# A change to a kernel

A Trainium2 kernel in raw Bass. Each change is traced through the code before it is run; then its result is given, and at the end why.

## The inputs

From the reference program:

~~~python
kernel_name = 'mk_adj_resnorm_d2_adj_r2_12ec9a'
~~~

The reference program's inputs, by name, type and shape:

~~~text
x: float32 [4096, 128]
adj: float32 [4096, 4096]
L0_gnn_gcn_w: float32 [128, 128]
L0_gnn_gcn_b: float32 [128]
L0_gnn_ln_g: float32 [128]
L0_gnn_ln_b: float32 [128]
L0_gnn_w_in: float32 [128, 512]
L0_gnn_conv_w: float32 [256, 4]
L0_gnn_conv_b: float32 [256]
L0_gnn_w_xp: float32 [256, 40]
L0_gnn_w_dt: float32 [8, 256]
L0_gnn_b_dt: float32 [256]
L0_gnn_A_log: float32 [256, 16]
L0_gnn_D_skip: float32 [256]
L0_gnn_w_out: float32 [256, 128]
L1_gnn_x2: float32 [4096, 128]
L1_gnn_eps1: float32 [1]
L1_gnn_eps2: float32 [1]
L1_gnn_W1: float32 [3, 128, 128]
L1_gnn_b1: float32 [3, 128]
L1_gnn_W2: float32 [3, 128, 128]
L1_gnn_b2: float32 [3, 128]
L1_gnn_Wm: float32 [128, 256]
L1_gnn_bm: float32 [128]
~~~

## The kernel

This version passes the check below. Parts that the changes do not touch are left out, as marked.

~~~python
import concourse.bass as bass
from concourse import mybir
from contextlib import ExitStack
F32 = mybir.dt.float32
ALU = mybir.AluOpType
ACT = mybir.ActivationFunctionType
P = 128
N = 4096
D = 128
T = 512
NC = N // T
JT = T // P
G = 2
Q = 32
S = 16
R = 8
KC = 4
HALO = KC - 1
L = 3
NBLK = N // T
RING = 4
SLOTS = 4
SLOTS_C = 3
AHEAD = 2
KEEP = 5
EPS = 1e-5
PIECES = 2
STAGES = 4
MOVES_0 = 2
WARM, WARM_W = 2, 256
LOG_EXP = "natural_log_exp_and_others"
ROW_B = 16
ROW_DT = (0, 64)
XP = 64
XP_ROWS = 16 + 2 * S
PACK = {}
_at = 0
for _n, _w in (("gcn_w", D), ("w_in", 4 * P), ("w_xp", G * (R + 2 * S)), ("w_out", G * D),
               ("W1", L * D), ("W2", L * D), ("Wm", 2 * D),
               ("ln_g", 1), ("ln_b", 1), ("conv_w", G * KC), ("conv_b", G),
               ("D_skip", G), ("A_log", G * S), ("b1", L), ("b2", L)):
    PACK[_n] = (_at, _at + _w)
    _at += _w
PACK_W = _at
def row(what, n, columns):
    return [(what, n, m) for m in columns]
ALL = range(NBLK)
ONE, X, X2, X1, DOUBLE = ("x", "x2"), ("x",), ("x2",), ("x1",), ("x2", "x1")
def mixed(*lists):
    return [b for q in range(max(len(p) for p in lists)) for p in lists for b in p[q:q + 1]]
RAMP = row(X, 0, ALL)
FILL_BLOCKS = row(X, 1, ALL)
FILL = {"gcn": 12, "in_x": 7, "x_proj": 3, "dt": 10}
CHUNK_BLOCKS = [
    [(("x2", "x"), 2, 0)] + row(ONE, 2, ALL[1:]) + row(ONE, 3, ALL[:2]),
    row(ONE, 3, ALL[2:]) + row(ONE, 4, ALL[:4]),
    row(ONE, 4, ALL[4:]) + row(X, 5, ALL[:6]) + row(X1, 2, (0, 1)) + row(X, 5, (6, 7)) + row(X1, 3, (0, 1))
    + row(X, 6, (0,)),
    row(X, 6, (1,)) + row(X1, 4, (0, 1)) + mixed(row(X, 6, ALL[2:]), row(X2, 0, ALL[3:])) + row(DOUBLE, 0, ALL[:3]),
    row(X, 7, (0,)) + row(DOUBLE, 1, (0, 1)) + mixed(row(X, 7, ALL[1:]), row(X2, 1, ALL[4:])) + row(DOUBLE, 1, (2, 3)),
    row(DOUBLE, 5, ALL[:4]) + row(X2, 5, (5, 6)) + row(DOUBLE, 5, (4,)) + row(X2, 5, (7,))
    + row(X1, 2, (2, 3, 4)) + row(X1, 4, (2, 3, 4)) + row(X1, 3, (2, 3, 4)),
    row(DOUBLE, 6, (0,)) + row(X1, 7, (0, 1)) + row(DOUBLE, 6, ALL[1:5]) + row(X2, 6, (6, 7)) + row(DOUBLE, 6, (5,))
    + row(X1, 0, (3, 4, 5)) + row(X1, 1, (4, 5)),
    row(X2, 7, (0, 1)) + row(DOUBLE, 7, ALL[2:6]) + row(X2, 7, (7,)) + row(DOUBLE, 7, (6,))
    + row(X1, 2, (5, 6)) + row(X1, 3, (5, 6)) + row(X1, 4, (5, 6)),
]
AFTER_BLOCKS = row(X1, 0, (6,)) + row(X1, 1, (6,)) + row(X1, 6, (6,)) + row(X1, 5, (5, 6))
TAIL_BLOCKS = [b for n in range(NC) for b in row(X1, n, (NC - 1,))]
X2_ROWS = (2, 3, 4, 0, 1, 5, 6, 7)
X1_FIRST = (0, 1, 5, 6)
SUMS = [("two", 2, (0, 1)), ("two", 3, (0, 1)),
        ("two", 4, (0, 1)), ("two", 0, (0, 1, 2)),
# ... lines 74 to 79 left out
BANK = [bank for bank, _, _ in SUMS]
LOADS = RAMP + FILL_BLOCKS
FIRST = []
for _blocks in CHUNK_BLOCKS:
    FIRST.append(len(LOADS))
    LOADS = LOADS + _blocks
AFTER_AT = len(LOADS)
LOADS = LOADS + AFTER_BLOCKS
TAIL_AT = len(LOADS)
LOADS = LOADS + TAIL_BLOCKS
assert sorted((part, n, m) for what, n, m in LOADS for part in what) == sorted(
    (part, n, m) for part in ("x", "x1", "x2") for n in range(NC) for m in range(NBLK))
def chunk_blocks(c):
    return CHUNK_BLOCKS[c]
def block_steps(blk):
    return [(part, jt) for part in blk[0] for jt in range(JT)]
def blocks_with(part, n):
    return [i for i, blk in enumerate(LOADS) if part in blk[0] and blk[1] == n]
FIRST_OF = {(part, n): blocks_with(part, n)[0] for part in ("x", "x2") for n in range(NC)}
LAST_OF = {(part, n): blocks_with(part, n)[-1] for part in ("x", "x2") for n in range(NC)}
X2_DOUBLE = [n for n in X2_ROWS if LOADS[LAST_OF["x2", n]][0] == DOUBLE]
SUM_OF = {i: next(q for q, (_, n, ms) in enumerate(SUMS) if blk[1] == n and blk[2] in ms)
          for i, blk in enumerate(LOADS) if "x1" in blk[0]}
OPENS = [min(i for i in SUM_OF if SUM_OF[i] == q) for q in range(len(SUMS))]
CLOSES = [max(i for i in SUM_OF if SUM_OF[i] == q) for q in range(len(SUMS))]
assert CLOSES == sorted(CLOSES)
def sum_before(no):
    return max([q for q in range(no) if BANK[q] == BANK[no]], default=-1)
def origin(c):
    return 4
def mlps(c):
    if c == 0:
        return []
    if c < NC - 1:
        return [(c - 1, (25, 27, 29, 31))]
    return [(6, (6, 9, 12, 15)), (7, (22, 24, 26, 28))]
def chain_steps(c):
    table = {}
    def put(unit, half, name, n):
        table.setdefault((unit, half), []).append((name, n))
    put(0, 1, "z", c)
    if c:
        put(1, 1, "out", c - 1)
    for q, halves in mlps(c):
        for l, at in enumerate(halves):
            put(at // 2, at % 2, f"mlp{l}", q)
    if c + 1 < NC:
        at = tuple(2 * origin(c) + q for q in (-2, 4, 9, 12))
        for name, q in zip(("gcn", "in_x", "x_proj", "dt"), at):
            put(q // 2, q % 2, name, c + 1)
    return table
COST = {"z": 2, "out": 2, "in_x": 2}
def spread_blocks(c):
    table = chain_steps(c)
    blocks = range(FIRST[c], FIRST[c] + len(chunk_blocks(c)))
    parts = []
    for i in blocks:
        what, _, m = LOADS[i]
        if what == ONE and m == NBLK - 2:
            parts += [(b, q) for lo in (0, JT) for b in (i, i + 1) for q in range(lo, lo + JT)]
        elif what != ONE or m < NBLK - 2:
            parts += [(i, q) for q in range(len(block_steps(LOADS[i])))]
    assert sorted(parts) == [(i, q) for i in blocks for q in range(len(block_steps(LOADS[i])))]
    fixed = [sum(COST.get(name, 1) for name, _ in table.get((u, h), ())) for u in range(S) for h in range(2)]
    share = (len(parts) + sum(fixed)) / (2 * S)
    done, at, units = 0.0, 0, []
    for slot in range(2 * S):
        done += fixed[slot]
        segment = []
        while at < len(parts) and (done + 0.5 <= share * (slot + 1) or slot == 2 * S - 1):
            i, q = parts[at]
            if segment and segment[-1][0] == i:
                segment[-1] = (i, segment[-1][1], q + 1)
            else:
                segment.append((i, q, q + 1))
            done += 1
            at += 1
        units.append(segment)
    return [[units[2 * u], units[2 * u + 1]] for u in range(S)]
BLOCKS = [spread_blocks(c) for c in range(NC)]
def unit_of(i, q):
    return next(((c, u) for c in range(NC) for u in range(S) for h in range(2)
                 for b, lo, hi in BLOCKS[c][u][h] if b == i and lo <= q < hi), None)
UNIT_OF = {i: unit_of(i, len(block_steps(LOADS[i])) - 1) for i in range(FIRST[0], FIRST[-1] + len(chunk_blocks(NC - 1)))}
def rows_complete(n, part):
    i = LAST_OF[part, n]
    return unit_of(i, block_steps(LOADS[i]).index((part, JT - 1)))
def sums_added(c, unit):
    return sum(1 for i in CLOSES if i in UNIT_OF and UNIT_OF[i] < (c, unit))
def sums_here(c, unit):
    before = (c, unit - 1) if unit else (c - 1, S - 1)
    return [no for no, i in enumerate(CLOSES) if UNIT_OF.get(i) == before]
for _no, _i in enumerate(OPENS):
    if BANK[_no] == "two" and _i in UNIT_OF:
        _c, _u = unit_of(_i, block_steps(LOADS[_i]).index(("x1", 0)))
        assert UNIT_OF[CLOSES[_no]][0] == _c and (_c, _u) >= (_c, 1)
        assert _c == NC - 1 or UNIT_OF[CLOSES[_no]][1] < origin(_c) + 2 or _u > origin(_c) + 5
def two_layer_graph_kernel(nc, blocks, x_d, x2_d, pack_d, w_dt_d, eps1_d, eps2_d, bm_d, gb_d, rows_d, out_d):
    ctx = ExitStack()
    with ctx:
        def sb(name, shape, dt=F32):
            return ctx.enter_context(nc.sbuf_tensor(name, shape, dt))
        def pb(name, shape=(P, T)):
            return ctx.enter_context(nc.psum_tensor(name, list(shape), F32))
        def sem(name):
            return ctx.enter_context(nc.semaphore(name))
        x_s = sb("x_s", [P, N // P, D])
        x2_s = sb("x2_s", [P, N // P, D])
        ring = sb("ring", [P, RING, JT, T])
# ... lines 189 to 191 left out
        dtu = sb("dtu", [P, 2, G, T])
        gate = sb("gate", [P, G, T])
        y = sb("y", [P, 2, G, T])
        bh = sb("bh", [P, 3, G, T])
        prod = sb("prod", [P, 2, G, T])
        spread = sb("spread", [P, SLOTS, T])
# ... lines 198 to 205 left out
        dbc = sb("dbc", [P, T])
        mb = sb("mb", [P, 2, T])
        x1 = sb("x1", [P, KEEP, JT, D])
# ... lines 209 to 215 left out
        A = sb("A", [P, G, S])
# ... lines 217 to 228 left out
        def w(name):
            return pack[:, PACK[name][0]:PACK[name][1]]
# ... lines 231 to 239 left out
        hr4 = hr[:, :].rearrange("p (t n) -> p t n", t=JT)
        r4 = dbc[:, :].rearrange("p (t n) -> p t n", t=JT)
        p_x = pb("p_x")
        p_x2 = pb("p_x2")
        p_two = pb("p_two")
        p_dA = [pb("p_dA0"), pb("p_dA1")]
        p_h = pb("p_h", (P, G, T))
        p_m = pb("p_m")
        p_m4 = p_m[:, :].rearrange("p (t n) -> p t n", t=JT)
        gb_tiles = gb[:, :].rearrange("p (t n) -> p t n", t=1).to_broadcast([P, JT, D])
        bm_tiles = bm[:, :].rearrange("p (t n) -> p t n", t=1).to_broadcast([P, JT, D])
        def both(row):
            return row.rearrange("p (g t) -> p g t", g=1).to_broadcast([P, G, T])
        s_pack, s_wdt, s_consts_in = sem("s_pack"), sem("s_wdt"), sem("s_consts_in")
        s_xs = [sem(f"s_xs{i}") for i in range(NBLK)]
        s_x2s = [sem(f"s_x2s{i}") for i in range(NBLK)]
        s_zero, s_A, s_idle = sem("s_zero"), sem("s_A"), sem("s_idle")
        s_wx3, s_scales, s_one_row = (sem(n) for n in ("s_wx3", "s_scales", "s_one_row"))
        s_bxzp, s_win, s_bias = (sem(n) for n in ("s_bxzp", "s_win", "s_bias"))
        s_tile = [sem(f"s_tile{i}") for i in range(PIECES * JT)]
        s_blk = [sem(f"s_blk{i}") for i in range(RING)]
        s_blk_used = sem("s_blk_used")
        s_rows, s_dA = sem("s_rows"), sem("s_dA")
        s_spread = [sem(f"s_spread{i}") for i in range(SLOTS)]
        s_spread_C = [sem(f"s_spread_C{i}") for i in range(SLOTS_C)]
        s_bmul, s_scan, s_cmul = sem("s_bmul"), sem("s_scan"), sem("s_cmul")
        s_state, s_acc = sem("s_state"), sem("s_acc")
        s_px, s_px2, s_ax, s_ax2 = (sem(n) for n in ("s_px", "s_px2", "s_ax", "s_ax2"))
        s_h0, s_gcn, s_gb, s_relu, s_hst, s_hrs, s_norm, s_turn, s_h = (sem(n) for n in (
            "s_h0", "s_gcn", "s_gb", "s_relu", "s_hst", "s_hrs", "s_norm", "s_turn", "s_h"))
        s_xc, s_halo, s_xcopy, s_xcv, s_tap, s_conv, s_u = (sem(n) for n in (
            "s_xc", "s_halo", "s_xcopy", "s_xcv", "s_tap", "s_conv", "s_u"))
        s_z, s_zcopy, s_gate = sem("s_z"), sem("s_zcopy"), sem("s_gate")
        s_dbcp, s_xpart, s_xsum, s_dbc = (sem(n) for n in ("s_dbcp", "s_xpart", "s_xsum", "s_dbc"))
        s_dtp, s_abs, s_sp, s_dtsum, s_dt, s_dtu, s_yinit = (sem(n) for n in (
            "s_dtp", "s_abs", "s_sp", "s_dtsum", "s_dt", "s_dtu", "s_yinit"))
        s_ysum, s_yg, s_o, s_r, s_stats, s_rv, s_shift, s_x1 = (sem(n) for n in (
            "s_ysum", "s_yg", "s_o", "s_r", "s_stats", "s_rv", "s_shift", "s_x1"))
        s_mm2, s_mr2, s_res0, s_res1, s_two_add = (sem(n) for n in ("s_mm2", "s_mr2", "s_res0", "s_res1", "s_two_add"))
        s_l, s_f, s_mg, s_fr, s_fst, s_fv, s_fin, s_fin_dve = (sem(n) for n in (
            "s_l", "s_f", "s_mg", "s_fr", "s_fst", "s_fv", "s_fin", "s_fin_dve"))
        s_out = [sem(f"s_out{i}") for i in range(STAGES)]
        def wait(eng, s, value):
            if value > 0:
                eng.wait_ge(s, value)
        def filled(i):
            return s_blk[i % RING], 16 * (i // RING + (i % RING >= PIECES))
        def sum_bank(no):
            return {"two": p_two, "x": p_x, "x2": p_x2}[BANK[no]]
        def stage(k):
            return dtu[:, k % STAGES // 2, k % 2, :].rearrange("p (t n) -> p t n", t=JT)
        def last_r(k):
            return prod[:, k % 4 // 2, k % 2, :].rearrange("p (t n) -> p t n", t=JT)
        def fcount(k, l):
            done = 0
            for t in range(NC + 5):
                for ll in (2, 1, 0):
                    kk = t - 1 - ll
                    if 0 <= kk < NC:
                        done += 1
                        if (kk, ll) == (k, l):
                            return done
            return 0
        def normalise(eng, k, tiles, part, s_done):
            if k >= STAGES:
                eng.wait_ge(s_out[k % STAGES], 16 * (k // STAGES))
            eng.wait_ge(s_fv, 2 * part + 2)
            for q in tiles:
                last = eng.tensor_scalar(stage(k)[:, q, :], last_r(k)[:, q, :], mv[:, k % 4, q, 0:1],
                                         rstd[:, k % 4, q:q + 1], ALU.subtract, ALU.mult)
            last.then_inc(s_done, 1)
        def end_parts(k):
            if not 0 <= k < NC:
                return []
            if k < NC - 1:
                return [(k, slice(0, JT))]
            return [(k, slice(0, JT // 2)), (k + 1, slice(JT // 2, JT))]
        def sums_of_y(i):
            return (S - 1) * (i // S) + min(i % S + 1, S - 1) if i >= 0 else 0
        def layer_bank(l):
            return (p_dA[0][:, :], p_dA[1][:, :], p_h[:, 0, :])[l]
        def merge_bank(part):
            return (p_h[:, 1, :], p_m[:, :])[part % 2].rearrange("p (t n) -> p t n", t=JT)
        block = ctx.enter_context(nc.Block())
        @block.sync
        def _(sp_):
            def load(i):
                _, n, m = LOADS[i]
                wait(sp_, s_blk_used, i - RING + 1)
                sp_.dma_start(ring[:, i % RING, :, :], blocks[n, m]).then_inc(s_blk[i % RING], 16)
            for i in range(PIECES):
                for jt in range(JT):
                    sp_.dma_start(ring[:, i, jt, :], blocks[0, i, :, jt]).then_inc(s_tile[JT * i + jt], 16)
            for k in range(PIECES, NBLK):
                load(k)
            for row in ROW_DT:
                sp_.dma_start(w_dt[row:row + R + 1, :], w_dt_d).then_inc(s_wdt, 16)
            sp_.dma_start(scale1[:, :], eps1_d).then_inc(s_consts_in, 16)
            sp_.dma_start(scale2[:, :], eps2_d).then_inc(s_consts_in, 16)
# ... lines 339 to 359 left out
        def _(pe):
            def first(i, part, jt):
                _, n, m = LOADS[i]
                bank, tiles, s_taken, taken = ((p_x, x_s, s_ax, n) if part == "x" else
                                               (p_x2, x2_s, s_ax2, X2_ROWS.index(n)))
                opens = jt == 0 and i == FIRST_OF[part, n]
                closes = jt == JT - 1 and i == LAST_OF[part, n]
                if opens:
                    wait(pe, s_taken, taken)
                if part == "x2" and jt == 0 and i < FIRST[1]:
                    pe.wait_ge(s_x2s[m], 16)
                return pe.matmul(bank[:, :], tiles[:, JT * m + jt, :], ring[:, i % RING, jt, :],
                                 start=opens, stop=closes)
            def second(i, jt, chunk, unit):
# ... lines 374 to 379 left out
                if opens:
# ... lines 381 to 385 left out
                    else:
                        pe.wait_ge(s_zcopy, G * (chunk + 1))
                        if unit > origin(chunk) and chunk + 1 < NC:
                            pe.wait_ge(s_dtu, G * (chunk + 1) + 1)
                return pe.matmul(sum_bank(no)[:, :], x1[:, m % KEEP, jt, :], ring[:, i % RING, jt, :],
                                 start=opens, stop=closes)
            def block_part(i, lo, hi, chunk=NC - 1, unit=S):
                steps = block_steps(LOADS[i])
                if lo == 0 and i >= PIECES:
                    pe.wait_ge(*filled(i))
                for q in range(lo, hi):
                    part, jt = steps[q]
                    last = second(i, jt, chunk, unit) if part == "x1" else first(i, part, jt)
                    if q == len(steps) - 1:
                        last.then_inc(s_blk_used, 1)
                    elif part in ("x", "x2") and jt == JT - 1 and i == LAST_OF[part, LOADS[i][1]]:
                        last.then_inc(s_px if part == "x" else s_px2, 1)
            def adjacency(c, unit, half):
                for i, lo, hi in BLOCKS[c][unit][half]:
                    block_part(i, lo, hi, c, unit)
            def step(name, n):
                if name == "gcn":
# ... lines 408 to 412 left out
                    for t in range(JT):
                        last = pe.matmul(p_m4[:, t, :], ax[:, n % 2, P * t:P * (t + 1)], gcn_w, start=True, stop=True)
                    last.then_inc(s_gcn, 1)
                elif name == "in_x":
                    pe.wait_ge(s_h, n + 1)
                    if n == 0:
                        pe.wait_ge(s_h0, 1)
                        pe.wait_ge(s_win, 1)
                    pe.matmul(p_m[:, :], w_in[:, 0:P], hr[:, :], start=True, stop=True).then_inc(s_xc, 1)
                    wait(pe, s_zcopy, G * n)
                    if n >= 1:
                        pe.wait_ge(s_two_add, 1 + sums_added(n - 1, origin(n - 1) + 2))
                    pe.matmul(p_two[:, :], w_in[:, P:2 * P], hr[:, :], start=True, stop=True).then_inc(s_xc, 1)
                elif name == "z":
                    pe.wait_ge(s_dtu, G * (n + 1))
                    wait(pe, s_res0, n - 1)
                    pe.matmul(p_m[:, :], w_in[:, P * G:P * (G + 1)], hr[:, :], start=True, stop=True).then_inc(s_z, 1)
                    pe.wait_ge(s_two_add, 1 + sums_added(n, 0))
                    pe.matmul(p_two[:, :], w_in[:, P * (G + 1):P * (G + 2)], hr[:, :],
                              start=True, stop=True).then_inc(s_z, 1)
                elif name == "x_proj":
                    pe.wait_ge(s_u, G * (n + 1))
# ... lines 435 to 437 left out
                elif name == "dt":
                    pe.wait_ge(s_dbc, n + 1)
                    for g, bank in ((1, p_two), (0, p_m)):
                        rows = slice(ROW_DT[g], ROW_DT[g] + R + 1)
                        pe.matmul(bank[:, :], w_dt[rows, P * g:P * (g + 1)], dbc[rows, :],
                                  start=True, stop=True).then_inc(s_dtp, 1)
                elif name == "out":
                    pe.wait_ge(s_yg, n + 1)
# ... lines 446 to 454 left out
                elif name == "mlp0":
                    pe.wait_ge(s_ax2, n + 1)
                    if n < 6:
                        pe.wait_ge(s_dtu, G * (n + 3))
                    elif n == 6:
                        pe.wait_ge(s_r, NC - 1)
                    else:
                        pe.wait_ge(s_res0, n)
                    pe.matmul(p_m[:, :], W2[:, 0, :], ax2[:, n % 2, :], start=True, stop=True).then_inc(s_mm2, 1)
                elif name in ("mlp1", "mlp2"):
                    l = int(name[3])
                    pe.wait_ge(s_mr2, L * n + l)
                    pe.matmul(p_m[:, :], W2[:, l, :], mb[:, (l - 1) % 2, :], start=True, stop=True).then_inc(s_mm2, 1)
                elif name == "mlp3":
                    pe.wait_ge(s_mr2, L * n + L)
                    for t in range(JT):
                        last = pe.matmul(p_m4[:, t, :], mb[:, 0, P * t:P * (t + 1)], Wm[:, 1, :],
                                         start=True, stop=True)
                    last.then_inc(s_mm2, 1)
            pe.wait_ge(s_idle, 1)
            for _ in range(WARM):
                pe.matmul(p_m[:, 0:WARM_W], sq[:, 0:P], sq[:, 0:WARM_W], start=True, stop=True)
            for k in range(NBLK):
                if k:
                    pe.wait_ge(s_xs[k], 16)
                if k < PIECES:
                    for jt in range(JT):
                        pe.wait_ge(s_tile[JT * k + jt], 32 if k == 0 and jt < 2 else 16)
                        block_part(k, jt, jt + 1)
                else:
                    block_part(k, 0, JT)
            pe.wait_ge(s_pack, 16)
            for q in range(2 * G):
                last = pe.matmul(p_h[:, 1, q:q + 1], w_in[:, P * q:P * (q + 1)], w("ln_b"), start=True, stop=True)
            last.then_inc(s_bxzp, 1)
            pe.wait_ge(s_wx3, 1)
            pe.wait_ge(s_wdt, 32)
            tile = 0
            for name in ("gcn", "in_x", "x_proj", "dt"):
                step(name, 0)
                for _ in range(FILL.get(name, 0)):
                    block_part(NBLK + tile // JT, tile % JT, tile % JT + 1)
                    tile += 1
            assert tile == JT * len(FILL_BLOCKS)
            for c in range(NC):
                table = chain_steps(c)
                for unit in range(S):
                    for half in range(2):
                        for name, n in table.get((unit, half), ()):
                            step(name, n)
                        adjacency(c, unit, half)
            block_part(AFTER_AT, 0, JT)
            step("out", NC - 1)
            for i in range(AFTER_AT + 1, TAIL_AT):
                block_part(i, 0, JT)
            for t in range(NC + 5):
                if t < NC:
                    block_part(TAIL_AT + t, 0, JT)
                if 0 <= t - 4 < NC:
                    k = t - 4
                    pe.wait_ge(s_f, fcount(k, 2))
                    for part, tiles in end_parts(k):
                        wait(pe, s_fr, part - 1)
                        for jt in range(JT)[tiles]:
                            last = pe.matmul(merge_bank(part)[:, jt, :], sq[:, P * jt:P * (jt + 1)], Wm[:, 0, :],
                                             start=True, stop=True)
                        last.then_inc(s_mg, 1)
                for l, src in ((2, ax[:, 1, :]), (1, hr[:, :]), (0, None)):
                    k = t - 1 - l
                    if 0 <= k < NC:
# ... lines 525 to 527 left out
                        else:
                            pe.wait_ge(s_two_add, SUM_OF[TAIL_AT + k] + 2)
                            wait(pe, s_f, fcount(k - 1, 0))
                            moving = acc2[:, T * k:T * (k + 1)]
                        pe.matmul(layer_bank(l), W1[:, l, :], moving, start=True, stop=True).then_inc(s_l, 1)
        @block.scalar
        def _(act):
            def decay(c, unit):
                i = S * c + unit
                if unit == 0:
                    act.wait_ge(s_dt, G * (c + 1))
                for g in range(G):
                    wait(act, s_scan, G * (i - 1) + g + 1)
                    act.activation(p_dA[g][:, :], dt_[:, c % 2, g, :], ACT.Exp,
                                   scale=A[:, g, unit:unit + 1]).then_inc(s_dA, 1)
            def spread_row(i):
                c, unit = i // S, i % S
                if unit == 0:
                    act.wait_ge(s_rows, 16 * (c + 1))
                wait(act, s_bmul, i - SLOTS + 1)
                act.dma_start(spread[:, i % SLOTS, :],
                              rows_d[c % 2, unit:unit + 1, :].to_broadcast([P, T])).then_inc(s_spread[i % SLOTS], 16)
            def spread_row_C(i):
                c, unit = i // S, i % S
                if unit == 0:
                    act.wait_ge(s_rows, 16 * (c + 1))
                wait(act, s_cmul, i - SLOTS_C + 1)
                act.dma_start(spread_C[:, i % SLOTS_C, :], rows_d[c % 2, S + unit:S + unit + 1, :].to_broadcast([P, T])
                              ).then_inc(s_spread_C[i % SLOTS_C], 16)
            def take_x(n):
                if LOADS[LAST_OF["x", n]][0] == ONE:
                    act.wait_ge(s_px, n - 1)
                else:
                    act.wait_ge(s_blk_used, LAST_OF["x", n] + 1)
                wait(act, s_gcn, n - 1)
                act.activation(ax[:, n % 2, :], p_x[:, :], ACT.Copy).then_inc(s_ax, 1)
            def take_x2(n):
                q = X2_ROWS.index(n)
                if LOADS[LAST_OF["x2", n]][0][-1] == "x2":
                    act.wait_ge(s_blk_used, LAST_OF["x2", n] + 1)
                else:
                    act.wait_ge(s_px2, 1 + X2_DOUBLE.index(n))
                wait(act, s_mm2, 4 * (q - 2) + 1)
                act.activation(ax2[:, q % 2, :], p_x2[:, :], ACT.Copy).then_inc(s_ax2, 1)
            def step(name, n):
                b = n % 2
                if name == "norm":
                    act.wait_ge(s_hst, 2 * n + 2)
                    act.activation(rstd[:, 2 + b, :], mv[:, 2 + b, :, 1], ACT.Ln, bias=eps_t[:, :]).then_inc(s_hrs, 1)
                    act.wait_ge(s_hrs, 4 * n + 1)
                    act.activation(rstd[:, 2 + b, :], rstd[:, 2 + b, :], ACT.Exp, scale=-0.5).then_inc(s_hrs, 1)
                    act.wait_ge(s_hrs, 4 * n + 2)
                    act.activation(nrstd_h[:, :], rstd[:, 2 + b, :], ACT.Copy, scale=-1.0).then_inc(s_hrs, 1)
                    act.wait_ge(s_hrs, 4 * n + 3)
                    for t in range(JT):
                        last = act.activation(shift_h[:, t:t + 1], mv[:, 2 + b, t, 0:1], ACT.Copy,
                                              scale=nrstd_h[:, t:t + 1])
                    last.then_inc(s_hrs, 1)
                    act.wait_ge(s_hrs, 4 * n + 4)
                    for t in range(JT):
                        last = act.activation(sq4[:, t, :], sq4[:, t, :], ACT.Identity,
                                              bias=shift_h[:, t:t + 1], scale=rstd[:, 2 + b, t:t + 1])
                    last.then_inc(s_norm, 1)
                elif name == "moves":
                    act.wait_ge(s_turn, n + 1)
                    wait(act, s_z, G * n)
                    for q in range(P // Q if n else MOVES_0):
                        for r in range(P // Q):
                            last = act.activation(hr4[Q * r:Q * (r + 1), :, Q * q:Q * (q + 1)],
                                                  turned[Q * q:Q * (q + 1), :, Q * r:Q * (r + 1)], ACT.Copy)
                    last.then_inc(s_h, 1)
                elif name == "in_x":
                    if n == 0:
# ... lines 601 to 619 left out
                elif name == "silu":
                    wait(act, s_dtu, G * n)
                    wait(act, s_yinit, G * n)
                    for g, bank in ((0, p_m), (1, p_two)):
# ... lines 624 to 630 left out
                elif name == "x_part":
                    act.wait_ge(s_dbcp, n + 1)
                    act.activation(sq[0:XP_ROWS, :], p_m[XP:XP + XP_ROWS, :], ACT.Copy).then_inc(s_xpart, 1)
                elif name == "rows":
                    act.wait_ge(s_xsum, n + 1)
                    act.dma_start(rows_d[b], dbc[ROW_B:ROW_B + 2 * S, :]).then_inc(s_rows, 16)
                    act.activation(dbc[ROW_DT[1]:ROW_DT[1] + R + 1, :], dbc[0:R + 1, :], ACT.Copy).then_inc(s_dbc, 1)
                elif name == "softplus":
                    for q, (g, bank) in enumerate(((1, p_two), (0, p_m))):
# ... lines 640 to 679 left out
            def steps_of(c):
                table = {}
                def put(unit, name, n):
                    table.setdefault(unit, []).append((name, n))
                put(0, "z", c)
                if c:
                    put(2, "x1", c - 1)
                if c == NC - 1:
                    put(2, "silu_gate", c)
                    put(2, "log_exp", c)
                for q, halves in mlps(c):
                    for l, at in enumerate(halves[:L]):
                        put(at // 2, f"mlp{l}", q)
                if c + 1 < NC:
                    o = origin(c)
                    put(o - 1, "norm", c + 1)
                    put(o, "moves", c + 1)
                    put(o + 2, "in_x", c + 1)
                    put(o + 3, "silu", c + 1)
                    put(o + 3, "silu_gate", c)
                    put(o + 3, "log_exp", c)
                    put(o + 4, "x_part", c + 1)
                    put(o + 5, "rows", c + 1)
                    put(o + 6, "softplus", c + 1)
                    put(o + 7, "dt_copy", c + 1)
                    put(o + 7, "y_init", c + 1)
                return table
# ... lines 707 to 713 left out
                elif k > 4:
                    act.wait_ge(*filled(k - 3))
                act.dma_start(x_s[:, JT * k:JT * (k + 1), :], x_d[k]).then_inc(s_xs[k], 16)
            act.dma_start(pack[:, :], pack_d).then_inc(s_pack, 16)
            act.preload_act_table_set(LOG_EXP)
            act.wait_ge(s_pack, 16)
            act.activation(A[:, :, :], w("A_log").rearrange("p (g s) -> p g s", g=G), ACT.Exp).then_inc(s_A, 1)
            act.wait_ge(s_A, 1)
            act.activation(A[:, :, :], A[:, :, :], ACT.Copy, scale=-1.0).then_inc(s_A, 1)
            take_x(0)
            for name in ("norm", "moves", "in_x", "silu", "log_exp", "x_part", "rows", "softplus", "dt_copy", "y_init"):
                step(name, 0)
                if name == "norm":
                    act.wait_ge(s_scales, 1)
                if name == "softplus":
                    for i in range(AHEAD):
                        spread_row(i)
            act.wait_ge(s_A, 2)
            for i in range(SLOTS_C):
                spread_row_C(i)
                if AHEAD + i < SLOTS:
                    spread_row(AHEAD + i)
            decay(0, 0)
            for c in range(NC):
                table = steps_of(c)
                for unit in range(S):
                    i = S * c + unit
                    if unit < S - 1:
                        decay(c, unit + 1)
                    elif c + 1 < NC:
                        decay(c + 1, 0)
                    if i + SLOTS < S * NC:
                        spread_row(i + SLOTS)
                    if i and i - 1 + SLOTS_C < S * NC:
                        spread_row_C(i - 1 + SLOTS_C)
                    if c == 0 and unit == 0:
                        take_x(1)
                    for name, n in table.get(unit, ()):
                        step(name, n)
                    for n in range(NC):
                        if n >= 2 and rows_complete(n, "x") == (c, unit):
                            take_x(n)
                        if rows_complete(n, "x2") == (c, unit):
                            take_x2(n)
            step("x1", NC - 1)
            for t in range(NC + 5):
                for l, dst in ((2, sq[:, :]), (1, ax[:, 1, :]), (0, hr[:, :])):
# ... lines 761 to 775 left out
        def _(dve):
            def scans(c, unit):
                i = S * c + unit
                dve.wait_ge(s_bmul, i + 1)
                wait(dve, s_cmul, i)
                if unit == 0:
                    wait(dve, s_yg, c)
                wait(dve, s_state, min(i, S * (NC - 1)))
                for g in range(G):
                    dve.wait_ge(s_dA, G * i + g + 1)
                    first = 0.0 if c == 0 else state[:, unit, g:g + 1]
                    dve.tensor_tensor_scan(p_h[:, g, :], p_dA[g][:, :], bh[:, i % 3, g, :], first,
                                           ALU.mult, ALU.add).then_inc(s_scan, 1)
            def times_C(c, unit):
                i = S * c + unit
# ... lines 791 to 794 left out
                if c < NC - 1:
                    dve.tensor_copy(state[:, unit, :], p_h[:, :, T - 1]).then_inc(s_state, 1)
                if unit < S - 1:
                    dve.tensor_tensor(prod[:, i % 2, :, :], p_h[:, :, :], both(spread_C[:, i % SLOTS_C, :]),
                                      ALU.mult).then_inc(s_cmul, 1)
                    return
                b = c % 2
                dve.wait_ge(s_state, min(i + 1, S * (NC - 1)))
                dve.tensor_tensor(p_h[:, :, :], p_h[:, :, :], both(spread_C[:, i % SLOTS_C, :]),
                                  ALU.mult).then_inc(s_cmul, 1)
                dve.wait_ge(s_cmul, i + 1)
                dve.wait_ge(s_acc, sums_of_y(i))
                dve.tensor_tensor(p_h[:, :, :], p_h[:, :, :], y[:, b, :, :], ALU.add).then_inc(s_ysum, 1)
                dve.wait_ge(s_ysum, c + 1)
                dve.wait_ge(s_gate, c + 1)
                dve.tensor_tensor(y[:, b, :, :], p_h[:, :, :], gate[:, :, :], ALU.mult).then_inc(s_yg, 1)
            def taps(n, g):
                bank = (p_m, p_two)[g]
                dve.wait_ge(s_xcv, G * n + g + 1)
                for k in range(KC - 1):
                    if k:
                        dve.wait_ge(s_tap, (KC - 2) * (G * n + g) + k)
                    dve.scalar_tensor_tensor(out=bank[:, :], in0=xcv[:, g, k:k + T], scalar=conv_w[:, g, k:k + 1],
                                             in1=bank[:, :], op0=ALU.mult, op1=ALU.add
                                             ).then_inc(s_tap if k < KC - 2 else s_conv, 1)
            def add_sum(no):
                n = SUMS[no][1]
                dve.wait_ge(s_blk_used, CLOSES[no] + 1)
                dve.tensor_tensor(acc2[:, T * n:T * (n + 1)], sum_bank(no)[:, :], acc2[:, T * n:T * (n + 1)],
                                  ALU.add).then_inc(s_two_add, 1)
            def statistics(src, s_st, n):
                for t in range(JT):
                    last = dve.bn_stats(bn6[:, t, :], src[:, t, :])
                last.then_inc(s_st, 1)
                dve.wait_ge(s_st, 2 * n + 1)
            def aggregate(s_st, b):
                for t in range(JT):
                    last = dve.bn_aggr(mv[:, b, t, :], bn6[:, t, :])
                return last
            def step(name, n):
                b = n % 2
                if name == "stats":
                    dve.wait_ge(s_gcn, n + 1)
                    dve.scalar_tensor_tensor(out=p_m4, in0=gb_tiles, scalar=-1.0, in1=p_m4,
                                             op0=ALU.mult, op1=ALU.max).then_inc(s_gb, 1)
                    dve.wait_ge(s_gb, n + 1)
                    dve.tensor_tensor(sq4, p_m4, gb_tiles, ALU.add).then_inc(s_relu, 1)
                    dve.wait_ge(s_relu, n + 1)
                    for t in range(JT):
                        last = dve.bn_stats(bn6[:, t, :], sq4[:, t, :])
                    last.then_inc(s_hst, 1)
                    dve.wait_ge(s_hst, 2 * n + 1)
                    for t in range(JT):
                        last = dve.bn_aggr(mv[:, 2 + b, t, :], bn6[:, t, :])
                    last.then_inc(s_hst, 1)
                elif name == "turn":
                    dve.wait_ge(s_norm, n + 1)
                    wait(dve, s_h, n)
                    dve.transpose(turned[:, :, :].rearrange("p t n -> p (t n)"), sq[:, :]).then_inc(s_turn, 1)
                elif name == "moves":
                    dve.wait_ge(s_turn, n + 1)
                    for q in range(MOVES_0, P // Q):
                        for r in range(P // Q):
                            last = dve.tensor_copy(hr4[Q * r:Q * (r + 1), :, Q * q:Q * (q + 1)],
                                                   turned[Q * q:Q * (q + 1), :, Q * r:Q * (r + 1)])
                    last.then_inc(s_h0, 1)
                elif name in ("taps0", "taps1"):
                    taps(n, int(name[4]))
                elif name == "x_sum":
# ... lines 864 to 869 left out
                    dve.scalar_tensor_tensor(out=dbc[0:XP_ROWS, :], in0=p_m[0:XP_ROWS, :], scalar=one_row[0:XP_ROWS, :],
                                             in1=sq[0:XP_ROWS, :], op0=ALU.add, op1=ALU.add).then_inc(s_xsum, 1)
                elif name == "dt_sum":
                    dve.wait_ge(s_sp, n + 1)
# ... lines 874 to 876 left out
                elif name == "dtu":
                    dve.wait_ge(s_u, G * (n + 1))
                    for q, (g, bank) in enumerate(((1, p_two), (0, p_m))):
                        dve.wait_ge(s_dt, G * n + q + 1)
                        dve.tensor_tensor(dtu[:, b, g, :], bank[:, :], u[:, g, :], ALU.mult).then_inc(s_dtu, 1)
                elif name == "out":
                    dve.wait_ge(s_o, n + 1)
# ... lines 884 to 897 left out
            def steps_of(c):
                table = {}
                def put(unit, place, name, n):
                    table.setdefault((unit, place), []).append((name, n))
                if c:
                    put(2, 0, "out", c - 1)
                for q, halves in mlps(c):
                    unit = halves[L] // 2
                    put(min(unit + 1, S - 1), int(unit == S - 1), "mlp3", q)
                if c + 1 < NC:
                    o = origin(c)
                    put(o - 1, 0, "stats", c + 1)
                    put(o, 0, "turn", c + 1)
                    put(o + 3, 0, "taps0", c + 1)
                    put(o + 3, 1, "taps1", c + 1)
                    put(o + 5, 0, "x_sum", c + 1)
                    put(o + 7, 0, "dt_sum", c + 1)
                    put(o + 7, 1, "dtu", c + 1)
                return table
            dve.memset(sq[:, :], 0.0).then_inc(s_idle, 1)
            dve.memset(eps_t[:, :], EPS)
            dve.wait_ge(s_pack, 16)
            dve.wait_ge(s_bxzp, 1)
            dve.tensor_scalar(w_in, w_in, w("ln_g"), None, ALU.mult).then_inc(s_win, 1)
            dve.tensor_copy(b_xz[:, :], p_h[:, 1, 0:2 * G]).then_inc(s_bias, 1)
            dve.wait_ge(s_bias, 1)
            for g in range(G):
                last = dve.scalar_tensor_tensor(out=b_cv[:, g:g + 1], in0=b_xz[:, g:g + 1],
                                                scalar=conv_w[:, g, HALO:KC], in1=conv_b[:, g:g + 1],
                                                op0=ALU.mult, op1=ALU.add)
            last.then_inc(s_bias, 1)
            dve.wait_ge(s_consts_in, 64)
            dve.tensor_scalar(scale1[:, :], scale1[:, :], 1.0, 1.0, ALU.add, ALU.add)
            dve.tensor_scalar(scale2[:, :], scale2[:, :], 1.0, 1.0, ALU.add, ALU.add).then_inc(s_scales, 1)
            dve.wait_ge(s_two_add, 1)
            for name in ("stats", "turn", "moves", "taps0", "taps1", "x_sum", "dt_sum", "dtu"):
                step(name, 0)
            for c in range(NC):
                table = steps_of(c)
                for unit in range(S):
                    scans(c, unit)
                    for no in sums_here(c, unit):
                        add_sum(no)
                    for name, n in table.get((unit, 0), ()):
                        step(name, n)
                    times_C(c, unit)
                    for name, n in table.get((unit, 1), ()):
                        step(name, n)
            for no in sums_here(NC, 0):
                add_sum(no)
            add_sum(SUM_OF[AFTER_AT])
            step("out", NC - 1)
            for no in range(SUM_OF[AFTER_AT + 1], SUM_OF[TAIL_AT]):
# ... lines 951 to 953 left out
            tiles = resid[:, JT * (NC - 1):JT * NC, :]
            dve.tensor_tensor(tiles, tiles, x1[:, (NC - 1) % KEEP, :, :], ALU.add).then_inc(s_res1, 1)
            for t in range(NC + 4):
                if t < NC:
# ... lines 958 to 967 left out
                        last = dve.bn_stats(bn6[:, q, :], last_r(k)[:, q, :])
                    last.then_inc(s_fst, 1)
                    dve.wait_ge(s_fst, 2 * part + 1)
                    for q in range(JT)[tiles]:
                        last = dve.bn_aggr(mv[:, k % 4, q, :], bn6[:, q, :])
                    last.then_inc(s_fst, 1)
            normalise(dve, NC - 2, range(JT), NC - 2, s_fin_dve)
            normalise(dve, NC - 1, range(JT // 2, JT), NC, s_fin_dve)
        @block.gpsimd
        def _(pool):
            def times_B(i):
                c, unit = i // S, i % S
                if unit == 0:
                    pool.wait_ge(s_dtu, G * (c + 1))
                wait(pool, s_scan, G * (i - 2))
                pool.wait_ge(s_spread[i % SLOTS], 16 * (i // SLOTS + 1))
                pool.tensor_tensor(bh[:, i % 3, :, :], both(spread[:, i % SLOTS, :]), dtu[:, c % 2, :, :],
                                   ALU.mult).then_inc(s_bmul, 1)
            def add_product(i):
                c, unit = i // S, i % S
                if unit == 0:
                    pool.wait_ge(s_yinit, G * (c + 1))
                pool.wait_ge(s_cmul, i + 1)
                wait(pool, s_acc, sums_of_y(i - 1))
                pool.tensor_tensor(y[:, c % 2, :, :], y[:, c % 2, :, :], prod[:, i % 2, :, :],
                                   ALU.add).then_inc(s_acc, 1)
            def step(name, n):
                if name == "resid":
                    pool.wait_ge(s_x1, n + 1)
                    tiles = resid[:, JT * n:JT * (n + 1), :]
                    if n in X1_FIRST:
                        pool.wait_ge(s_consts_in, 64)
                        pool.tensor_tensor(tiles, bm_tiles, x1[:, n % KEEP, :, :], ALU.add).then_inc(s_res1, 1)
                    else:
                        pool.wait_ge(s_res0, X2_ROWS.index(n) + 1)
                        pool.tensor_tensor(tiles, tiles, x1[:, n % KEEP, :, :], ALU.add).then_inc(s_res1, 1)
            pool.memset(xcv[:, :, 0:HALO], 0.0)
            pool.memset(one_row[:, :], 0.0)
            pool.memset(wx3[:, :, :], 0.0).then_inc(s_zero, 1)
            pool.wait_ge(s_zero, 1)
            pool.affine_select(out=one_row[:, :], in_=one_row[:, :], compare_op=ALU.not_equal, fill=1.0,
                               base=-R, pattern=[[0, 1]], channel_multiplier=1).then_inc(s_one_row, 1)
            pool.memset(acc2[:, :], 0.0).then_inc(s_two_add, 1)
            pool.wait_ge(s_pack, 16)
            pool.tensor_copy(wx3[:, :, 0:R], w_xp[:, :, 0:R])
            pool.tensor_copy(wx3[:, :, ROW_B:ROW_B + S], w_xp[:, :, R:R + S])
            pool.tensor_copy(wx3[:, :, ROW_B + S:ROW_B + 2 * S], w_xp[:, :, R + S:R + 2 * S]).then_inc(s_wx3, 1)
            for i in range(AHEAD):
                times_B(i)
            for c in range(NC):
                for unit in range(S):
                    i = S * c + unit
                    if unit:
                        add_product(i - 1)
                    if i + AHEAD < S * NC:
                        times_B(i + AHEAD)
                    if unit == 5 and c:
                        step("resid", c - 1)
            for k in range(NC - 2):
                normalise(pool, k, range(JT), k, s_fin)
            normalise(pool, NC - 1, range(JT // 2), NC - 1, s_fin)
def kernel(**inputs):
    import numpy as np
# ... lines 1031 to 1033 left out
    def rows(m):
        m = m.reshape(m.shape[0], -1)
        return m.reshape(-1, P, m.shape[1]).transpose(1, 0, 2).reshape(P, -1)
# ... lines 1037 to 1054 left out
    d = {k: nc.dram_tensor(k, v.shape, F32, kind="ExternalInput").ap() for k, v in arrays.items()}
    out = nc.dram_tensor("out_tiles", (NC, P, JT, D), F32, kind="ExternalOutput").ap()
    def spread(ap):
        return ap.rearrange("(a n) -> a n", a=1).to_broadcast([P, ap.shape[0]])
    rows_d = nc.dram_tensor("bc_rows", (2, 2 * S, T), F32, kind="Internal").ap()
# ... lines 1060 to 1065 left out
~~~

## The check

Each version is built for the chip and then run in the instruction-level simulator with its race detector on. The run must end, and the outputs must be finite and agree with the reference within bounds. A version can fail by a data race, a semaphore race, a deadlock, NaN or inf, wrong values, a read of memory that it has not written, or a refusal by the build. The simulator fills memory that was never written with NaN and refuses most reads of bytes that still belong to an earlier tile.

## Change 1, to the kernel above

~~~diff
--- before.py
+++ after.py
@@ -50,12 +50,11 @@
     return [b for q in range(max(len(p) for p in lists)) for p in lists for b in p[q:q + 1]]
 RAMP = row(X, 0, ALL)
 FILL_BLOCKS = row(X, 1, ALL)
-FILL = {"gcn": 12, "in_x": 7, "x_proj": 3, "dt": 10}
+FILL = {"gcn": 10, "in_x": 7, "x_proj": 3, "dt": 12}
 CHUNK_BLOCKS = [
     [(("x2", "x"), 2, 0)] + row(ONE, 2, ALL[1:]) + row(ONE, 3, ALL[:2]),
     row(ONE, 3, ALL[2:]) + row(ONE, 4, ALL[:4]),
-    row(ONE, 4, ALL[4:]) + row(X, 5, ALL[:6]) + row(X1, 2, (0, 1)) + row(X, 5, (6, 7)) + row(X1, 3, (0, 1))
-    + row(X, 6, (0,)),
+    row(ONE, 4, ALL[4:]) + row(X, 5, ALL) + row(X1, 2, (0, 1)) + row(X, 6, (0,)) + row(X1, 3, (0, 1)),
     row(X, 6, (1,)) + row(X1, 4, (0, 1)) + mixed(row(X, 6, ALL[2:]), row(X2, 0, ALL[3:])) + row(DOUBLE, 0, ALL[:3]),
     row(X, 7, (0,)) + row(DOUBLE, 1, (0, 1)) + mixed(row(X, 7, ALL[1:]), row(X2, 1, ALL[4:])) + row(DOUBLE, 1, (2, 3)),
     row(DOUBLE, 5, ALL[:4]) + row(X2, 5, (5, 6)) + row(DOUBLE, 5, (4,)) + row(X2, 5, (7,))
@@ -124,7 +123,7 @@
         for l, at in enumerate(halves):
             put(at // 2, at % 2, f"mlp{l}", q)
     if c + 1 < NC:
-        at = tuple(2 * origin(c) + q for q in (-2, 4, 9, 12))
+        at = tuple(2 * origin(c) + q for q in (-2, 4, 10, 13))
         for name, q in zip(("gcn", "in_x", "x_proj", "dt"), at):
             put(q // 2, q % 2, name, c + 1)
     return table
@@ -265,8 +264,8 @@
         s_bmul, s_scan, s_cmul = sem("s_bmul"), sem("s_scan"), sem("s_cmul")
         s_state, s_acc = sem("s_state"), sem("s_acc")
         s_px, s_px2, s_ax, s_ax2 = (sem(n) for n in ("s_px", "s_px2", "s_ax", "s_ax2"))
-        s_h0, s_gcn, s_gb, s_relu, s_hst, s_hrs, s_norm, s_turn, s_h = (sem(n) for n in (
-            "s_h0", "s_gcn", "s_gb", "s_relu", "s_hst", "s_hrs", "s_norm", "s_turn", "s_h"))
+        s_pick, s_row_0, s_h0, s_gcn, s_gb, s_relu, s_hst, s_hrs, s_norm, s_turn, s_h = (sem(n) for n in (
+            "s_pick", "s_row_0", "s_h0", "s_gcn", "s_gb", "s_relu", "s_hst", "s_hrs", "s_norm", "s_turn", "s_h"))
         s_xc, s_halo, s_xcopy, s_xcv, s_tap, s_conv, s_u = (sem(n) for n in (
             "s_xc", "s_halo", "s_xcopy", "s_xcv", "s_tap", "s_conv", "s_u"))
         s_z, s_zcopy, s_gate = sem("s_z"), sem("s_zcopy"), sem("s_gate")
@@ -316,6 +315,7 @@
             return [(k, slice(0, JT // 2)), (k + 1, slice(JT // 2, JT))]
         def sums_of_y(i):
             return (S - 1) * (i // S) + min(i % S + 1, S - 1) if i >= 0 else 0
+        pick = x1[0:XP_ROWS, 0, 0, :]
         def layer_bank(l):
             return (p_dA[0][:, :], p_dA[1][:, :], p_h[:, 0, :])[l]
         def merge_bank(part):
@@ -492,6 +492,9 @@
             tile = 0
             for name in ("gcn", "in_x", "x_proj", "dt"):
                 step(name, 0)
+                if name == "dt":
+                    pe.wait_ge(s_pick, 2)
+                    pe.matmul(p_h[:, 0, :], pick, dbc[0:XP_ROWS, :], start=True, stop=True).then_inc(s_row_0, 1)
                 for _ in range(FILL.get(name, 0)):
                     block_part(NBLK + tile // JT, tile % JT, tile % JT + 1)
                     tile += 1
@@ -545,8 +548,9 @@
                 if unit == 0:
                     act.wait_ge(s_rows, 16 * (c + 1))
                 wait(act, s_bmul, i - SLOTS + 1)
-                act.dma_start(spread[:, i % SLOTS, :],
-                              rows_d[c % 2, unit:unit + 1, :].to_broadcast([P, T])).then_inc(s_spread[i % SLOTS], 16)
+                q = (i - 1) % SLOTS
+                act.dma_start(spread[:, q, :],
+                              rows_d[c % 2, unit:unit + 1, :].to_broadcast([P, T])).then_inc(s_spread[q], 16)
             def spread_row_C(i):
                 c, unit = i // S, i % S
                 if unit == 0:
@@ -726,13 +730,13 @@
                 if name == "norm":
                     act.wait_ge(s_scales, 1)
                 if name == "softplus":
-                    for i in range(AHEAD):
+                    for i in range(1, AHEAD + 1):
                         spread_row(i)
             act.wait_ge(s_A, 2)
             for i in range(SLOTS_C):
                 spread_row_C(i)
-                if AHEAD + i < SLOTS:
-                    spread_row(AHEAD + i)
+                if AHEAD + 1 + i < SLOTS:
+                    spread_row(AHEAD + 1 + i)
             decay(0, 0)
             for c in range(NC):
                 table = steps_of(c)
@@ -932,6 +936,11 @@
             dve.wait_ge(s_two_add, 1)
             for name in ("stats", "turn", "moves", "taps0", "taps1", "x_sum", "dt_sum", "dtu"):
                 step(name, 0)
+            dve.wait_ge(s_row_0, 1)
+            dve.wait_ge(s_dtu, G)
+            for g in range(G):
+                last = dve.tensor_tensor(bh[:, 0, g, :], p_h[:, 0, :], dtu[:, 0, g, :], ALU.mult)
+            last.then_inc(s_bmul, 1)
             for c in range(NC):
                 table = steps_of(c)
                 for unit in range(S):
@@ -980,8 +989,9 @@
                 if unit == 0:
                     pool.wait_ge(s_dtu, G * (c + 1))
                 wait(pool, s_scan, G * (i - 2))
-                pool.wait_ge(s_spread[i % SLOTS], 16 * (i // SLOTS + 1))
-                pool.tensor_tensor(bh[:, i % 3, :, :], both(spread[:, i % SLOTS, :]), dtu[:, c % 2, :, :],
+                q = (i - 1) % SLOTS
+                pool.wait_ge(s_spread[q], 16 * ((i - 1) // SLOTS + 1))
+                pool.tensor_tensor(bh[:, i % 3, :, :], both(spread[:, q, :]), dtu[:, c % 2, :, :],
                                    ALU.mult).then_inc(s_bmul, 1)
             def add_product(i):
                 c, unit = i // S, i % S
@@ -1007,12 +1017,17 @@
             pool.wait_ge(s_zero, 1)
             pool.affine_select(out=one_row[:, :], in_=one_row[:, :], compare_op=ALU.not_equal, fill=1.0,
                                base=-R, pattern=[[0, 1]], channel_multiplier=1).then_inc(s_one_row, 1)
+            pool.memset(pick, 0.0).then_inc(s_pick, 1)
+            pool.wait_ge(s_pick, 1)
+            pool.affine_select(out=pick, in_=pick, compare_op=ALU.not_equal, fill=1.0, base=-ROW_B,
+                               pattern=[[0, D]], channel_multiplier=1).then_inc(s_pick, 1)
             pool.memset(acc2[:, :], 0.0).then_inc(s_two_add, 1)
             pool.wait_ge(s_pack, 16)
             pool.tensor_copy(wx3[:, :, 0:R], w_xp[:, :, 0:R])
             pool.tensor_copy(wx3[:, :, ROW_B:ROW_B + S], w_xp[:, :, R:R + S])
             pool.tensor_copy(wx3[:, :, ROW_B + S:ROW_B + 2 * S], w_xp[:, :, R + S:R + 2 * S]).then_inc(s_wx3, 1)
-            for i in range(AHEAD):
+            pool.wait_ge(s_bmul, 1)
+            for i in range(1, AHEAD):
                 times_B(i)
             for c in range(NC):
                 for unit in range(S):
~~~

### Trace

**1. The hunks, in order.**
- `FILL`: gcn 12 to 10, dt 10 to 12. Chunk 2 blocks: `X 5` becomes contiguous and `X 6 (0)` moves ahead of `X1 3`.
- `chain_steps`: x_proj moves from half-slot 17 to 18, dt from 20 to 21.
- New semaphores `s_pick` and `s_row_0`. `pick` is an alias of `x1[0:48, 0, 0, :]`.
- PE: a matmul of `pick` with `dbc[0:48]` into `p_h[:, 0, :]` after dt(0).
- ACT: the `spread` slot becomes `(i - 1) % SLOTS`; initial rows are 1, 2 and then 3. Row 0 is never fetched.
- DVE: writes `bh[:, 0]` and increments `s_bmul`.
- Pool: builds `pick`, waits on `s_bmul`, starts `times_B` at 1.

**2. FILL and coverage.** 10+7+3+12 = 32 = `JT * len(FILL_BLOCKS)`. Chunk 2 holds the same set of blocks, so the sorted assert still holds.

**3. Does the chunk 2 order break a sum or a bank?** Its steps are 32 (ONE 4), 32 (X 5), 8, 4, 8 = 84, and fixed cost 13 gives share 97/32 = 3.03.
- X 5 ends at step 63, slot 23 (unit 11). X 6 opens at step 72 and waits `s_ax` for 6, which ACT gives in unit 11.
- Sum 2 opens at step 64 (slot 24, unit 12), above the limit of 9, and closes in unit 13.
- Sum 3 opens at step 76, slot 28. The DVE adds sum 2 in unit 14, after `scans`, whose dA ACT issued in unit 13 before its mlp step. There is no cycle.

**4. Can the later x_proj and dt lock PE against ACT?** ACT runs `x_part` in unit 8 before any take of unit 8. A row completing in slots 16 or 17 whose successor opens before slot 18 would hang. The same holds for softplus in unit 10 and slot 20.
- Chunk 0: x of row 2 ends in slot 22.
- Chunk 1, share 93/32: x of row 3 ends at step 39, 46 done before it, and 46.5 <= 2.90625*16 = 46.5, so slot 15, unit 7. Its x2 ends at step 47, slot 19, unit 9. The next x2 opens at step 52 in slot 20; ACT takes x2 in unit 9, after `rows` and before softplus.
- Chunk 2: x of row 4 in unit 4, x2 in unit 6. Chunk 3: x of row 6 in slot 22. Chunk 4: about slot 24. Chunk 5: x2 ends in slot 18, and the next x2 opens in chunk 6.

No such pair exists. A "two" sum opening in slot 20 would also hang on `s_dtu`. In chunk 5 the X1 groups open at steps 52, 64 and 76: slot 19 and then 23 or later. A "two" bank at slot 19 (unit 9) would fail the printed assert, before the change as well. Part of `SUMS` is left out.

**5. Is `pick` correct and written first?** Pool does the memset, `wait_ge(s_pick, 1)`, then `affine_select` with `base=-ROW_B`, which is zero at partition 16: ones on row 16. PE waits `s_pick` for 2. Row 16 of `dbc` is B row 0, and x_sum writes `dbc[0:XP_ROWS]`, 48 rows. PE's dt waits `s_dbc`, which ACT raises after `s_xsum`, so `dbc` is ready. Both operands start at partition 0; 512 fp32 columns fill one bank. The real x1 tile 0 is produced only after DVE steps that follow `wait_ge(s_row_0, 1)`. This use closes.

**6. `p_h` and `bh`.** The earlier `p_h` write was `p_h[:, 1, q:q + 1]`, another bank. DVE waits `s_row_0` and `s_dtu` for 2, then multiplies one PSUM input by one SBUF input, which the Trainium skill's PSUM page permits (at most one PSUM tensor input). `scans(0, 0)` waits `s_bmul` for 1, set by the second product, before overwriting `p_h[:, 0, :]`. `bh` slot 0 is next written by `times_B(3)`, which waits `s_scan` for 2.

**7. `s_bmul` with two incrementers.** The DVE gives 1, and Pool waits for it before its own first increment, so counts stay ordered. `times_B(1)` skips the `s_dtu` wait (unit 1), but the DVE's increment follows its own `s_dtu` wait, so `dtu` is ordered through it. Pool built `pick` earlier, so there is no cycle.

**8. `spread` slots.** Row 1 in slot 0, 2 in 1, 3 in 2, 4 in 3; row 5 reuses slot 0 and waits `s_bmul` for 2, meaning `times_B(1)` is done. Fill count for row 5 is 16*(4//4+1) = 32. Row 127 goes to slot 126 % 4 = 2 with count 16*32, the 32nd fill there. Slot reuse and counts agree.

**9. What ordered the DRAM rows before the first fetch?** The writer is `act.dma_start(rows_d[b], dbc[...]).then_inc(s_rows, 16)` in step "rows". Formerly the first call was `spread_row(0)`, so ACT waited `s_rows` for 16, and that covered row 1 too.

Now the first calls are `range(1, AHEAD + 1)`, i = 1 and 2, units 1 and 2. The condition is false for both. The other wait, `wait(act, s_bmul, i - SLOTS + 1)`, has values -2 and -1 and is skipped. Both DMAs are issued with no wait on the write.

Does another path order them? Between "rows" and the fetches ACT runs the `dbc` copy and softplus. The copy raises `s_dbc`, PE runs dt, and softplus consumes `s_dtp`; that chain starts from the copy, not from the DMA's completion. The next printed ACT wait on `s_rows` is `spread_row_C(0)`, after rows 1 and 2 are issued. Row 3 comes after that wait and is covered.

Does the shared ACT queue order them? The Trainium skill's DMA page says that two DMAs through the same engine or queue are not ordered, and that a read of what an earlier DMA wrote must wait for its completion semaphore. So the reads of `rows_d[0, 1]` and `rows_d[0, 2]` are unordered against the write of `rows_d[0]`. The rest of softplus is left out; nothing printed puts an `s_rows` wait there.

**10. Later chunks.** `spread_row(16)` has unit 0 and waits `s_rows` for 32, so only chunk 0 loses its guard.

**11. Weighing.** Matmul path, slot arithmetic, `s_bmul` counts and the moved chain steps hold. The lost `s_rows` wait leaves a DRAM read after write unordered on every schedule. If timing were unlucky the fetch could also bring unwritten bytes, but softplus lies between, so late data is less likely than the race report. The forecast is a data race on `rows_d`.

Verdict before the run: it fails with a data race (chance of passing: 10 in 100).

### Result

The version failed with a data race.

~~~text
RaceCondition: Single-core race (core 0)
READ(bc_rows) without proper synchronization with prior op WRITE(bc_rows) that updates s_rows to 16, but this READ only waited on s_rows >= 0. Both are SDMA packets (numbered per (queue, engine) ring, over the whole run, in the order their producers registered them): prior is packets on HWDGE queue of Activation (qActDynamicHW) engines 0,1,2,3,4,5,6,7,8,9,10,11,12,13,14,15 (#10 on engine 0); current is packets on HWDGE queue of Activation (qActDynamicHW) engines 0,1,2,3,4,5,6,7,8,9,10,11,12,13,14,15 (#11 on engine 0): the two DMAs spray these bytes over their engines differently (or the simula [cut]
Prior Instruction I-1994 : ACT DMACopy wait:S[s_xsum]>=1 out=[dt.float32@bc_rows_set:[[512, 32], [1, 512]]] in=[dt.float32@dbc_set+8192:[[512, 32], [1, 512]]] queue=qActDynamicHW mode=Copy oob_is_err=True cce_op=AluOpType.bypass single_packet=False ant_dge_precooked=True  update:S[s_rows]+=16
Current Instruction I-2004 : ACT DMACopy out=[dt.float32@spread_set:[[2048, 128], [1, 512]]] in=[dt.float32@bc_rows_set+512:[[0, 128], [1, 512]]] queue=qActDynamicHW mode=Copy oob_is_err=True cce_op=AluOpType.bypass single_packet=False ant_dge_precooked=True  update:S[s_spread0]+=16
  F
~~~

## Trying a fix

Step 9 found this fault: the prior I-1994 is the "rows" DMA that raises `s_rows` to 16, and the current I-2004, whose source offset 512 is row 1, is `spread_row(1)`, which "only waited on s_rows >= 0". Row 2 shares it.

~~~diff
--- before.py
+++ after.py
@@ -731,4 +731,5 @@
                     act.wait_ge(s_scales, 1)
                 if name == "softplus":
+                    act.wait_ge(s_rows, 16)
                     for i in range(1, AHEAD + 1):
                         spread_row(i)
~~~

ACT now waits for the full 16 of chunk 0's `s_rows` before it issues rows 1 and 2; row 3 follows in the same queue order. Later chunks keep their wait at unit 0. The awaited DMA was issued in step "rows" and depends on nothing after it, so no deadlock arises and no count changes. The remaining risk is a second fault hidden behind this one, in the moved chain steps or left-out lines. Chance of passing: 85 in 100.

The patched version passed the check.

The run confirms that the wait on `s_rows` before row 1 removes the reported race, and the check then passes on the patched version, which was not run on a chip. Row 2 is covered because ACT issues it later. It cures the fault by awaiting completion; ACT holds the two fetches, and everything it issues after them, until the rows have landed, as the kernel before the change did at the same place.

## Why change 1 failed

The deciding rule is from the DMA page of the Trainium skill: a DMA that reads what an earlier DMA wrote is not ordered after that write by sharing its queue, so the engine that issues the read must first wait for the writer's completion semaphore. Before the change, `spread_row(0)` made that wait, and ACT issued row 1 after it, so row 1 was covered. A chip could read stale rows in the failing version; whether softplus usually gives the write enough time was not run.

The trace in hindsight. Step 9 decided it. It covers row 2 as well, which the printed text of the message does not name.

The recounts of steps 3, 4 and 8 hold: chunk 2 gives 84 steps, 13 fixed and share 97/32; chunk 1 meets 46.5 exactly at slot 15; row 127 is the 32nd fill of slot 2.

Step 4 rests partly on left-out `SUMS` lines and says so. Step 9 notes the unseen rest of softplus, and the message settles that no `s_rows` wait lies there. The pass of the patched version supports steps 2 to 8 in the simulator. Step 11's view that late data is less likely than the race report is a guess about timing.

To carry over. When a change drops the first trip of a loop whose wait is conditional on that trip, check which later trips relied on the wait, and do not count on the same DMA queue to order a read after a write.
